# WKV time mixing followed by a top-8 routed expert feed-forward

A Trainium2 kernel in raw Bass, and a series of changes to it. Each change is traced through the code, then its result is given.

The kernel normalises 1024 tokens, runs a decayed softmax recurrence (WKV) as vector-engine scans, adds the result to the input, and sends it through a gated expert feed-forward with top-8 routing. Five engine programs run side by side and are ordered only by counting semaphores, several of which receive a starting increment so that the first wait passes. The first two units of two tiles each are mixed at start-up, while tile 4 (`early`, begun at start-up) and the three later tiles use slot 2 and are worked on between the expert steps of half 0. Each expert step projects into `g_ps` and `u_ps`, gates and weights the result into `t_sb`, splits it into `t_hi` and `t_lo`, and accumulates the down projection in `y_ps`. Weights are loaded into two slots in turn, and each half ends by transposing `y_sb` into `out_ps`, adding it to `x1` and storing.

## The inputs

The reference program's inputs, by name, type and shape:

~~~text
x: float32 [16, 64, 256]
ctx_2048: float32 [16, 64, 256]
L0_xattn_w: float32 [256]
L0_xattn_u: float32 [256]
L0_ffn_gate_w: float32 [256, 32]
L0_ffn_w_gate: float32 [32, 256, 96]
L0_ffn_w_up: float32 [32, 256, 96]
L0_ffn_w_down: float32 [32, 96, 256]
~~~

## The kernel

This version passes the check below. Parts that the changes do not touch are left out, as marked.

~~~python
from contextlib import ExitStack
import concourse.bass as bass
from concourse import mybir
F32 = mybir.dt.float32
F32R = mybir.dt.float32r
BF16 = mybir.dt.bfloat16
ALU = mybir.AluOpType
ACT = mybir.ActivationFunctionType
AX = mybir.AxisListType
P = 128
TOP = 8
EPS = 1e-5
START_MAX = -1e38
RESET = -2e38
NO_WEIGHT = -1e4
class Chain:
    def __init__(self, engine, sem):
        self.engine, self.sem, self.count, self.turn = engine, sem, 0, None
    def link(self, instruction):
        self.count += 1
        instruction.then_inc(self.sem, 1)
        at = self.count if self.turn is None else self.turn * self.per_turn + self.count
        self.engine.wait_ge(self.sem, at)
    def enter(self, turn, per_turn):
        self.turn, self.per_turn, self.entered = turn, per_turn, self.count
    def leave(self, turns):
        assert self.count - self.entered == self.per_turn, (self.count - self.entered, self.per_turn)
        self.count += (turns - 1) * self.per_turn
        self.turn = None
# ... lines 30 to 34 left out
def program(nc, x, ctx_in, decay, bonus, gate_w, w_gate, w_up, w_down, out):
    NB, S, C = x.shape
    E, _, INTER = w_gate.shape
    T = NB * S
    TILES = T // P
    HALF = T // 2
    HT = TILES // 2
    KT = C // P
    BPT = P // S
    NT = 2
    BK = NT * BPT * KT
    SP1 = S + 1
    CAP = 2 * (T * TOP // E)
    FT = E * INTER // P
    EG = 4
    GT = EG * INTER // P
    GF = EG * INTER
    GROUPS = E // EG
    assert GT * P == GF and CAP >= HALF and KT == 2 and GROUPS % 2 == 0
    PART = KT * GF
# ... lines 55 to 61 left out
    with ExitStack() as stack:
        def sb(name, shape, dt=F32):
            return stack.enter_context(nc.sbuf_tensor(name, shape, dt))
        def sem(name):
            return stack.enter_context(nc.semaphore(name))
# ... lines 67 to 91 left out
        PAIRS = BPT * KT
# ... lines 93 to 120 left out
        bank = [stack.enter_context(nc.psum_tensor(f"bank{i}", [P, 512], F32)) for i in range(8)]
# ... lines 122 to 141 left out
        k_ready, v_ready, steps_ready = sem("k_ready"), sem("v_ready"), sem("steps_ready")
        den_ready, inv_ready, e2v_ready = sem("den_ready"), sem("inv_ready"), sem("e2v_ready")
        expo_ready, fact_ready, mixed_ready, mixed_turned = sem("expo_ready"), sem("fact_ready"), sem("mixed_ready"), sem("mixed_turned")
        h_normed, h_turned, h_hi_ready, h_lo_ready = sem("h_normed"), sem("h_turned"), sem("h_hi_ready"), sem("h_lo_ready")
        logits_ready, max_ready, expd_ready = sem("logits_ready"), sem("max_ready"), sem("expd_ready")
        mask_ready, ranks_ready, parts_ready, parts_turned, route_ready = sem("mask_ready"), sem("ranks_ready"), sem("parts_ready"), sem("parts_turned"), sem("route_ready")
        ev_ready, h_lo_kept = sem("ev_ready"), sem("h_lo_kept")
        w_hi_ready, w_lo_ready = sem("w_hi_ready"), sem("w_lo_ready")
        w_turned, g_ready, u_ready, down_done = sem("w_turned"), sem("g_ready"), sem("u_ready"), sem("down_done")
        s_ready, t1_ready, t_ready, t_hi_ready, t_lo_ready = sem("s_ready"), sem("t1_ready"), sem("t_ready"), sem("t_hi_ready"), sem("t_lo_ready")
        y_done, y_copied, y_turned, out_ready = sem("y_done"), sem("y_copied"), sem("y_turned"), sem("out_ready")
        first_units = [Unit(n, NT * n, NT, n, (n, n + 3), False) for n in range(2)]
        LATER = HT
        def later(n):
            return Unit(n, n + 2, 1, 2, (n * 2, n * 2 + 1), True)
        early = Unit(2, HT, 1, 2, (2, 5), True)
        first_routed = Unit(0, 0, HT, 0, None, False)
        early_routed = Unit(1, HT, 1, 1, None, True)
        def later_routed(n):
            return Unit(n - 1, n + 2, 1, 1, None, True)
        ROUTED = 1 + LATER
        TURNS = GROUPS // 2
        STEPS = GROUPS * GT
        TURN_STEPS = 2 * GT
        def raw_parts(slot, part):
            r = raw[slot][:, part, :]
            if part < 2:
                return r.rearrange("p (e k i) -> p k e i", e=EG, k=KT)
            return r
# ... lines 171 to 178 left out
        def down_weight(w, slot, j, m):
            return w[slot][:, 2, j * C:(j + 1) * C].rearrange("p (c k) -> p k c", k=KT)[:, m, :]
        block = stack.enter_context(nc.Block())
        @block.sync
        def _(sp):
            for u in first_units:
                sp.dma_start(x_sb[:, u.tile:u.tile + NT, :], xt[:, u.tile:u.tile + NT, :]).then_inc(x_landed[u.n], 16)
            sp.dma_start(x_sb[:, HT:, :], xt[:, HT:, :]).then_inc(x_landed[2], 16)
            def load(slot, group):
                experts = bass.ds(group * EG, EG)
                for part, w in ((0, wg_dram), (1, wu_dram)):
                    sp.dma_start(raw[slot][:, part, :].rearrange("p (e n) -> p e n", e=EG),
                                 w[:, experts, :]).then_inc(raw_landed[slot], 16)
                sp.dma_start(raw[slot][:, 2, :].rearrange("p (n c) -> p n c", n=GT),
                             wd_dram[:, bass.ds(group * GT, GT), :]).then_inc(raw_landed[slot], 16)
            sp.dma_start(ctx_tile[:], ct[:, HT:HT + 1, :]).then_inc(tile_landed, 16)
            load(0, 0)
            load(1, 1)
            def load_context(n):
                sp.wait_ge(v_turned, n)
                sp.dma_start(ctx_tile[:], ct[:, bass.ds(n + 2, 1), :]).then_inc(tile_landed, 16)
            def reload(half, slot, it, group):
                done = it * 6 + (half * GROUPS + slot + 1) * 3
                sp.wait_ge(w_hi_ready, done)
                sp.wait_ge(w_lo_ready, done)
                load(slot, group)
            for half in range(2):
                with sp.Fori(0, TURNS - 1) as it:
                    if half == 0:
                        load_context(it + 3)
                    for slot in range(2):
                        reload(half, slot, it, it * 2 + (2 + slot))
                if half == 0:
                    for slot in range(2):
                        reload(half, slot, TURNS - 1, slot)
            for half in range(2):
                sp.wait_ge(out_ready, half + 1)
                tiles = slice(half * HT, (half + 1) * HT)
                sp.dma_start(ot[:, tiles, :], x1[:, tiles, :]).then_inc(out_stored, 16)
            sp.wait_ge(out_stored, 32)
        @block.gpsimd
        def _(pool):
            pool.sem_inc(t_lo_ready, 1)
            chain = Chain(pool, pool_chain)
            pool.memset(ident[:], 0.0)
            pool.memset(ident_bf[:], 0.0)
            pool.memset(expert3[:], 0.0)
            pool.memset(zeros_bf[:], 0.0)
            pool.memset(ones_bf[:], 1.0)
            chain.link(pool.memset(earlier[:], 1.0))
            pool.affine_select(out=ident[:], in_=ident[:], compare_op=ALU.not_equal, fill=1.0, base=0,
                               pattern=[[-1, P]], channel_multiplier=1).then_inc(consts_ready, 1)
            pool.affine_select(out=ident_bf[:], in_=ident_bf[:], compare_op=ALU.not_equal, fill=1.0, base=0,
# ... lines 232 to 266 left out
            for u in first_units:
                power(u, u.second_norm)
            state_values(early)
            new_values(early)
            split_low(0, 2, 0)
            power(early, early.second_norm)
            def product_low(n, k):
                pool.wait_ge(t_hi_ready, n + 2)
                pool.wait_ge(down_done, n + 1)
                pool.tensor_tensor(t_lo[k % 2][:], t_sb[:], t_hi[k % 2][:].bitcast(F32), ALU.subtract).then_inc(t_lo_ready, 1)
            def turn(half, it, front, back, final=False):
                for k in range(TURN_STEPS):
                    if front and k == 0:
                        power(front, front.first_norm)
                    product_low(it * TURN_STEPS + (half * STEPS + k), k)
                    if front and k == 5:
                        power(front, front.second_norm)
                    ahead = k // GT + 1
                    if ahead == 1 or not final:
                        split_low(ahead % 2, k % GT, it * 2 + (half * GROUPS + ahead))
                    if back and k == 0:
                        keep_low(back)
                    if front and k == 2:
                        state_values(front)
                        new_values(front)
# ... lines 292 to 294 left out
            with pool.Fori(0, TURNS - 1) as it:
                turn(1, it, None, None)
            turn(1, TURNS - 1, None, None, final=True)
        @block.scalar
        def _(act):
            act.dma_start(ctx_sb[:], ct[:, 0:HT, :]).then_inc(ctx_landed, 16)
            act.dma_start(decay_sb[:], decay.rearrange("(p k) -> p k", k=KT)).then_inc(small_landed, 16)
            act.dma_start(bonus_sb[:], bonus.rearrange("(p k) -> p k", k=KT)).then_inc(small_landed, 16)
            act.dma_start(gate_sb[:], gate_w.rearrange("(p k) e -> p k e", k=KT)).then_inc(small_landed, 16)
            act.wait_ge(small_landed, 48)
            nc.scalar.activation(gate_hi[:], gate_sb[:], ACT.Copy).then_inc(gate_hi_ready, 1)
            act.sem_inc(t_hi_ready, 1)
            act.sem_inc(silu_fetched, 1)
            chain = Chain(act, act_chain)
            def take(u, turned, at, pad, ready):
                act.wait_ge(turned, u.n + 1)
                to = pad[u.slot][:, :, 1:].rearrange("p (b k) s -> p k b s", k=KT)
                fr = at[u.slot][:, 0:KT * u.tiles * P].rearrange("p (k b s) -> p k b s", k=KT, s=S)
                nc.scalar.activation(to, fr, ACT.Copy).then_inc(ready, 1)
            def take_k(u):
                take(u, k_turned if u.slot < 2 else v_turned, k_ps, kpad, k_ready)
            def take_v(u):
                take(u, v_turned, v_ps, vpad, v_ready)
            def exps(u):
                act.wait_ge(expo_ready, u.n + 1)
                for pair, ready in ((1, steps_ready), (0, fact_ready)):
                    sign = 1.0
                    if u.slot < 2:
                        sign = -1.0
                        nc.scalar.activation(expo[u.slot][:, pair, :, 1:], diffs[u.slot][:, pair], ACT.Relu, scale=-1.0)
                        chain.link(nc.scalar.activation(expo[u.slot][:, pair + 2, :, 1:], diffs[u.slot][:, pair], ACT.Relu))
                    nc.scalar.activation(fact[u.slot][:, pair::2], expo[u.slot][:, pair::2], ACT.Exp, scale=sign).then_inc(ready, 1)
            def invert(u):
                act.wait_ge(den_ready, u.n + 1)
                inv = kpad[u.slot][:, :, 1:]
                chain.link(nc.scalar.activation(inv, diffs[u.slot][:, 1], ACT.Ln))
                nc.scalar.activation(inv, inv, ACT.Exp, scale=-1.0).then_inc(inv_ready, 1)
            def spread_experts():
                act.wait_ge(consts_ready, 2)
                nc.scalar.activation(spread[:], expert3[:, :, None].to_broadcast([3 * E, E, INTER]), ACT.Copy).then_inc(tables_ready, 1)
            def take_h(u):
                act.wait_ge(h_turned, u.n + 1)
                cols = u.tiles * P
                fr = h_ps[u.slot][:, 0:KT * cols].rearrange("p (k t) -> p k t", k=KT)
                if u.slot < 2:
                    at = u.tile * P
                    nc.scalar.activation(h_hi[:, :, at:at + cols], fr, ACT.Copy).then_inc(h_hi_ready, 1)
                else:
                    nc.scalar.activation(tile_hi[:], fr, ACT.Copy).then_inc(h_hi_ready, 1)
                    act.wait_ge(h_hi_ready, u.n + 1)
                    nc.scalar.activation(h_hi[:, :, bass.ds(u.tile * P, P)], tile_hi[:].bitcast(F32), ACT.Copy)
            def route_exps(u):
                act.wait_ge(max_ready, u.n + 1)
                for t in range(u.tiles):
                    last = nc.scalar.activation(expd[u.slot][:, t, :], logits_ps[u.slot][:, t * E:(t + 1) * E], ACT.Exp,
                                                bias=neg_max[u.slot][:, t:t + 1])
                last.then_inc(expd_ready, 1)
            def take_route(u):
                act.wait_ge(parts_turned, u.n + 1)
                cols = u.tiles * P
                fr = parts_ps[u.slot][0:3 * E, 0:cols]
                nc.scalar.activation(route[:, bass.ds(u.tile * P, cols)], fr, ACT.Copy).then_inc(route_ready, 1)
            def fetch_silu(n):
                act.wait_ge(silu_fetched, n + 1)
                nc.scalar.activation(table_out[:], table_in[:], ACT.Silu).then_inc(silu_fetched, 1)
            def split_high(slot, part, group):
                act.wait_ge(raw_landed[slot], group * 24 + (48 - slot * 24))
                if not isinstance(group, int) or group >= 2:
                    act.wait_ge(down_done, (group - 1) * GT + 2)
                nc.scalar.activation(split_view(whi, slot, part), raw_parts(slot, part), ACT.Copy).then_inc(w_hi_ready, 1)
            for stage in (take_k, take_v, exps):
                for u in first_units:
                    stage(u)
            take_k(early)
            take_v(early)
            for u in first_units:
                invert(u)
            split_high(0, 0, 0)
            spread_experts()
            for part in (1, 2):
                split_high(0, part, 0)
            for u in first_units:
                take_h(u)
            exps(early)
            route_exps(first_routed)
            def step(n, k, between=None):
                act.wait_ge(g_ready, n + 1)
                act.wait_ge(t1_ready, n + 1)
                nc.scalar.activation(s_sb[:], g_ps[k % 2][:], ACT.Silu).then_inc(s_ready, 1)
                if between:
                    between()
                act.wait_ge(t_ready, n + 2)
                act.wait_ge(down_done, n + 1)
                nc.scalar.activation(t_hi[k % 2][:], t_sb[:], ACT.Copy).then_inc(t_hi_ready, 1)
            def turn(half, it, front, back, routed, first_turn=False, final=False):
                def all_exps():
                    if back:
                        route_exps(routed)
                    if front:
                        exps(front)
                    fetch_silu(it * 2)
                beside = {2: all_exps}
                if first_turn:
                    beside[0] = lambda: take_route(first_routed)
                if half == 0 and not first_turn:
                    fetch_silu(it * 2 - 1)
                for k in range(TURN_STEPS):
                    step(it * TURN_STEPS + (half * STEPS + k), k, beside.get(k) if half == 0 else None)
                    if back and k == 0:
                        take_h(back)
                    if front and k == 1:
                        take_k(front)
                        take_v(front)
                    ahead = k // GT + 1
                    if ahead == 1 or not final:
                        split_high(ahead % 2, k % GT, it * 2 + (half * GROUPS + ahead))
                    if back and k == TURN_STEPS - 1:
                        take_route(routed)
            def take_y(half):
                act.wait_ge(y_done, half + 1)
                if half:
                    act.wait_ge(y_turned, half)
                nc.scalar.activation(y_sb[:, 0, :], y_ps[0][:], ACT.Copy).then_inc(y_copied, 1)
            turn(0, 0, later(3), later(2), later_routed(2), first_turn=True)
            with act.Fori(1, TURNS - 1) as it:
                turn(0, it, later(it + 3), later(it + 2), later_routed(it + 2))
            turn(0, TURNS - 1, None, later(TURNS + 1), later_routed(TURNS + 1))
            take_y(0)
            with act.Fori(0, TURNS - 1) as it:
                turn(1, it, None, None, None)
            turn(1, TURNS - 1, None, None, None, final=True)
            take_y(1)
        @block.tensor
        def _(pe):
            def turn_kv(u):
                if u is first_units[0]:
                    pe.wait_ge(consts_ready, 1)
                pe.wait_ge(k_normed, u.n + 1)
                if u.slot < 2:
                    context = ctx_sb[:, u.tile:u.tile + u.tiles, :]
                else:
                    pe.wait_ge(tile_landed, (u.n - 1) * 16)
                    if u is not early:
                        pe.wait_ge(h_normed, u.n)
                    context = ctx_tile[:]
                for to, src, turned in ((k_ps[u.slot], normed[u.slot][:], k_turned), (v_ps[u.slot], context, v_turned)):
                    if turned is v_turned and u.slot < 2:
                        pe.wait_ge(ctx_landed, 16)
                    for t in range(u.tiles):
                        rows = src[:, t, :].rearrange("p (c k) -> p k c", k=KT)
                        for k in range(KT):
                            at = (k * u.tiles + t) * P
                            last = nc.tensor.transpose(to[:, at:at + P], rows[:, k, :], ident[:])
                    last.then_inc(turned, 1)
            def turn_mixed(u):
                pe.wait_ge(mixed_ready, u.n + 1)
                for t in range(u.tiles):
                    for k in range(KT):
                        at = (t * KT + k) * P
                        last = nc.tensor.transpose(mixed_ps[u.slot][:, at:at + P],
                                                   mixed[u.slot][:, (k * u.tiles + t) * P:(k * u.tiles + t + 1) * P], ident[:])
                last.then_inc(mixed_turned, 1)
            def turn_h(u):
                pe.wait_ge(h_normed, u.n + 1)
                if u.slot == 2:
                    pe.wait_ge(route_ready, u.n - 1)
                for t in range(u.tiles):
                    rows = normed[u.slot][:, t, :].rearrange("p (c k) -> p k c", k=KT)
                    for k in range(KT):
                        at = (k * u.tiles + t) * P
                        last = nc.tensor.transpose(h_ps[u.slot][:, at:at + P], rows[:, k, :], ident[:])
                last.then_inc(h_turned, 1)
            def logits(u):
                if u is first_routed:
                    pe.wait_ge(gate_ready, 1)
                for t in range(u.tiles):
                    if t % NT == 0:
                        pe.wait_ge(h_hi_ready, u.n + (t // NT + 1 if u is first_routed else 2))
                        pe.wait_ge(h_lo_ready, u.n + (t // NT + 1 if u is first_routed else 2))
                    if u is first_routed:
                        cols = slice((u.tile + t) * P, (u.tile + t + 1) * P)
                        hi, lo = h_hi[:, :, cols], h_lo[:, :, cols]
                    else:
                        hi, lo = tile_hi[:], tile_lo[:]
                    terms = [(a, b, k) for k in range(KT) for a, b in ((hi, gate_hi), (hi, gate_lo), (lo, gate_hi))]
                    for n, (a, b, k) in enumerate(terms):
                        last = nc.tensor.matmul(logits_ps[u.slot][:, t * E:(t + 1) * E], a[:, k, :], b[:, k, :],
                                                start=(n == 0), stop=(n == len(terms) - 1))
                last.then_inc(logits_ready, 1)
            def ranks(u):
                pe.wait_ge(mask_ready, u.n + 1)
                if u is first_routed:
                    pe.wait_ge(consts_ready, 2)
                to = ranks_ps[u.slot]
                if u.capped:
                    for t in range(u.tiles):
                        for s in range(t + 1):
                            nc.tensor.matmul(to[:, t * E:(t + 1) * E], (earlier if s == t else ones_bf)[:], mask[u.slot][:, s, :],
                                             start=(s == 0), stop=(s == t))
                for s in range(u.tiles):
                    last = nc.tensor.matmul(to[:, u.tiles * E:(u.tiles + 1) * E], ones_bf[:], mask[u.slot][:, s, :],
                                            start=(s == 0), stop=(s == u.tiles - 1))
                last.then_inc(ranks_ready, 1)
            def turn_parts(u):
                pe.wait_ge(parts_ready, u.n + 1)
                to = parts_ps[u.slot]
                for t in range(u.tiles):
                    last = nc.tensor.transpose(to[0:3 * E, t * P:(t + 1) * P], parts[u.slot][:, t, :], ident_bf[:])
                last.then_inc(parts_turned, 1)
            def project(n, half, part, slot, j, odd, group):
                tokens = slice(half * HALF, (half + 1) * HALF)
                ps, ready = ((g_ps[odd], g_ready), (u_ps, u_ready))[part]
                if part == 1:
                    pe.wait_ge(t_ready, n + 1)
                elif not isinstance(n, int) or n >= 2:
                    pe.wait_ge(s_ready, n - 1)
                if j == 0:
                    pe.wait_ge(w_hi_ready, group * 3 + (part + 1))
                    pe.wait_ge(w_lo_ready, group * 3 + (part + 1))
                terms = [(w, h, k) for k in range(KT) for w, h in ((whi, h_hi), (whi, h_lo), (wlo, h_hi))]
                for i, (w, h, k) in enumerate(terms):
                    last = nc.tensor.matmul(ps[:], up_weight(w, slot, part, k, j), h[:, k, tokens],
                                            start=(i == 0), stop=(i == len(terms) - 1))
                last.then_inc(ready, 1)
            def weights(n, half, tile):
                pe.wait_ge(t1_ready, n + 1)
                nc.tensor.matmul(w_ps[:], spread[:].rearrange("p e i -> p (e i)")[:, bass.ds(tile * P, P)],
                                 route[:, half * HALF:(half + 1) * HALF], start=True, stop=True).then_inc(w_turned, 1)
            def down(n, slot, j, odd, group):
                if j == 0:
                    pe.wait_ge(w_hi_ready, group * 3 + 3)
                    pe.wait_ge(w_lo_ready, group * 3 + 3)
                pe.wait_ge(t_hi_ready, n + 2)
                for m in range(KT):
                    nc.tensor.matmul(y_ps[m][:], down_weight(whi, slot, j, m), t_hi[odd][:], start=False, stop=False)
                    nc.tensor.matmul(y_ps[m][:], down_weight(wlo, slot, j, m), t_hi[odd][:], start=False, stop=False)
                pe.wait_ge(t_lo_ready, n + 2)
                for m in range(KT):
                    last = nc.tensor.matmul(y_ps[m][:], down_weight(whi, slot, j, m), t_lo[odd][:], start=False, stop=False)
                last.then_inc(down_done, 1)
            def start_sums():
                for m in range(KT):
                    nc.tensor.matmul(y_ps[m][:], zeros_bf[:, 0:P], zeros_bf[:], start=True, stop=False)
            def end_sums():
                for m in range(KT):
                    last = nc.tensor.matmul(y_ps[m][:], zeros_bf[:, 0:P], zeros_bf[:], start=False, stop=True)
                last.then_inc(y_done, 1)
            def turn_output(half):
                pe.wait_ge(y_copied, 2 * (half + 1))
                if half:
                    pe.wait_ge(out_ready, half)
                for t in range(HT):
                    to = out_ps[t // 2]
                    for k in range(KT):
                        at = ((t % 2) * KT + k) * P
                        last = nc.tensor.transpose(to[:, at:at + P], y_sb[:, k, t * P:(t + 1) * P], ident[:])
                last.then_inc(y_turned, 1)
            def turn(half, it, front, back, routed, first_turn=False, last_turn=False):
                for k in range(TURN_STEPS):
                    n = it * TURN_STEPS + (half * STEPS + k)
                    slot, j = k // GT, k % GT
                    if half or not first_turn or k:
                        project(n, half, 1, slot, j, k % 2, it * 2 + (half * GROUPS + slot))
                    if first_turn and k == 0:
                        pe.wait_ge(route_ready, ROUTED if half else 1)
                        if half == 0:
                            pe.wait_ge(tables_ready, 1)
                    weights(n, half, it * TURN_STEPS + k)
                    if front and k == 1:
                        turn_kv(front)
                    if back and k == 1:
                        logits(routed)
                    if back and k == 3:
                        ranks(routed)
                    if front and k == 5:
                        turn_mixed(front)
                    if back and k == 5:
                        turn_parts(routed)
                    if k < TURN_STEPS - 1 or not last_turn:
                        project(n + 1, half, 0, (k + 1) // GT % 2, (k + 1) % GT, (k + 1) % 2,
                                it * 2 + (half * GROUPS + (k + 1) // GT))
                    elif half == 0:
                        pe.wait_ge(h_lo_kept, LATER)
                        project(n + 1, 1, 0, 0, 0, 0, GROUPS)
                    if first_turn and half == 0 and k == 0:
                        turn_mixed(early)
                    if k > 0:
                        down(n - 1, (k - 1) // GT, (k - 1) % GT, (k - 1) % 2, it * 2 + (half * GROUPS + (k - 1) // GT))
                    elif not first_turn:
                        down(n - 1, 1, GT - 1, 1, None)
                    else:
                        if half:
                            turn_output(0)
                        start_sums()
                    if back and k == 0:
                        turn_h(back)
            pe.sem_inc(down_done, 2)
            for u in (*first_units, early):
                turn_kv(u)
            for stage in (turn_mixed, turn_h):
                for u in first_units:
                    stage(u)
            logits(first_routed)
            project(0, 0, 0, 0, 0, 0, 0)
            ranks(first_routed)
            project(0, 0, 1, 0, 0, 0, 0)
            turn_parts(first_routed)
            turn(0, 0, later(3), later(2), later_routed(2), first_turn=True)
            with pe.Fori(1, TURNS - 1) as it:
                turn(0, it, later(it + 3), later(it + 2), later_routed(it + 2))
            turn(0, TURNS - 1, None, later(TURNS + 1), later_routed(TURNS + 1), last_turn=True)
            down(STEPS - 1, 1, GT - 1, 1, None)
            end_sums()
            turn(1, 0, None, None, None, first_turn=True)
            with pe.Fori(1, TURNS - 1) as it:
                turn(1, it, None, None, None)
            turn(1, TURNS - 1, None, None, None, last_turn=True)
            down(2 * STEPS - 1, 1, GT - 1, 1, None)
# ... lines 613 to 615 left out
        def _(dve):
# ... lines 617 to 628 left out
            def settle():
                dve.sem_inc(settled, 1)
# ... lines 631 to 633 left out
            def norm_stats(u, src):
# ... lines 635 to 639 left out
                link(last)
                nc.vector.tensor_scalar(var[u.slot][:], mv[u.slot][:, :, 1], EPS, None, ALU.add).then_inc(var_ready, 1)
            def norm_apply(u, src, ready, norm):
                dve.wait_ge(rstd_ready, norm + 1)
# ... lines 644 to 647 left out
            def stats_x(u):
                dve.wait_ge(x_landed[u.slot], 16)
                norm_stats(u, x_sb)
            def norm_x(u):
                norm_apply(u, x_sb, k_normed, u.first_norm)
# ... lines 653 to 660 left out
            def flat(a):
                return a.rearrange("p b s -> p (b s)")
            def exponents(u):
                dve.wait_ge(k_ready, u.n + 1)
                bk = u.tiles * BPT * KT
                k_, o_ = kpad[u.slot][:], opad[u.slot][:]
                link(nc.vector.tensor_tensor_scan(flat(o_), flat(decays[:, 0:bk, :]), flat(k_), 0.0, ALU.add, ALU.max))
                for k in range(KT):
                    now = k_.rearrange("p (b k) s -> p b k s", k=KT)[:, :, k, 1:]
                    was = o_.rearrange("p (b k) s -> p b k s", k=KT)[:, :, k, 0:S]
                    d = diffs[u.slot][:].rearrange("p q (b k) s -> p q b k s", k=KT)
                    nc.vector.scalar_tensor_tensor(out=d[:, 0, :, k, :], in0=now, scalar=bonus_sb[:, k:k + 1], in1=was,
                                                   op0=ALU.add, op1=ALU.subtract)
                    last = nc.vector.scalar_tensor_tensor(out=d[:, 1, :, k, :], in0=was, scalar=decay_sb[:, k:k + 1], in1=now,
                                                          op0=ALU.add, op1=ALU.subtract)
                if u.slot < 2:
                    last.then_inc(expo_ready, 1)
                    return
                link(last)
                nc.vector.tensor_scalar(expo[u.slot][:, 0:2, :, 1:], diffs[u.slot][:], 0.0, None, ALU.min)
                nc.vector.tensor_scalar(expo[u.slot][:, 2:4, :, 1:], diffs[u.slot][:], -1.0, 0.0,
                                        ALU.mult, ALU.min).then_inc(expo_ready, 1)
            def state_q(u):
                dve.wait_ge(steps_ready, u.n + 1)
                e, a2, a, e2 = (fact[u.slot][:, q] for q in range(4))
                den = diffs[u.slot][:, 1]
                link(nc.vector.tensor_tensor_scan(flat(state[u.slot][:, 1]), flat(a2), flat(e2), 0.0, ALU.mult, ALU.add))
                dve.wait_ge(fact_ready, u.n + 1)
                link(nc.vector.tensor_tensor(den, a[:, :, 1:], state[u.slot][:, 1, :, 0:S], ALU.mult))
                last = nc.vector.tensor_tensor(den, den, e[:, :, 1:], ALU.add)
                if u.slot < 2:
                    last.then_inc(den_ready, 1)
                else:
                    link(last)
            def state_p(u):
                _, a2, a, _ = (fact[u.slot][:, q] for q in range(4))
                num, den = (diffs[u.slot][:, q] for q in range(2))
                if u.slot == 2:
                    nc.vector.reciprocal(den, den)
                dve.wait_ge(e2v_ready, u.n + 1)
                link(nc.vector.tensor_tensor_scan(flat(state[u.slot][:, 0]), flat(a2), flat(ev2[u.slot][:]), 0.0, ALU.mult, ALU.add))
                link(nc.vector.tensor_tensor(num, a[:, :, 1:], state[u.slot][:, 0, :, 0:S], ALU.mult))
            def mix(u):
                dve.wait_ge(ev_ready, u.n + 1)
                num, den = (diffs[u.slot][:, q] for q in range(2))
                link(nc.vector.tensor_tensor(num, num, opad[u.slot][:, :, 1:], ALU.add))
                if u.slot < 2:
                    dve.wait_ge(inv_ready, u.n + 1)
                    r, near = kpad[u.slot][:, :, 1:], vpad[u.slot][:, :, 1:]
                    link(nc.vector.tensor_tensor(near, den, r, ALU.mult))
                    link(nc.vector.scalar_tensor_tensor(out=den, in0=near, scalar=2.0, in1=r, op0=ALU.subtract, op1=ALU.mult))
                by_token = lambda v: v.rearrange("p (b k) s -> p b k s", k=KT)
                y = mixed[u.slot][:].rearrange("p (k b s) -> p b k s", k=KT, s=S)
                nc.vector.tensor_tensor(y, by_token(num), by_token(den), ALU.mult).then_inc(mixed_ready, 1)
            def add_mixed(u):
                dve.wait_ge(mixed_turned, u.n + 1)
                for t in range(u.tiles):
# ... lines 718 to 722 left out
                norm_stats(u, x1)
            def norm_h(u):
                norm_apply(u, x1, h_normed, u.second_norm)
            def h_low(u):
                dve.wait_ge(h_hi_ready, u.n + 1)
                cols = slice(u.tile * P, (u.tile + u.tiles) * P) if u.slot < 2 else None
                fr = h_ps[u.slot][:, 0:KT * u.tiles * P].rearrange("p (k t) -> p k t", k=KT)
                hi, lo = (h_hi[:, :, cols], h_lo[:, :, cols]) if u.slot < 2 else (tile_hi[:], tile_lo[:])
                nc.vector.tensor_tensor(lo, fr, hi.bitcast(F32), ALU.subtract).then_inc(h_lo_ready, 1)
            def largest(u):
                dve.wait_ge(logits_ready, u.n + 1)
                n = slice(0, u.tiles)
                lg = logits_ps[u.slot][:, 0:u.tiles * E].rearrange("p (n e) -> p n e", e=E)
                nc.vector.tensor_reduce(neg_max[u.slot][:, n], lg, AX.X, ALU.max, negate=True).then_inc(max_ready, 1)
            def choose(u):
                dve.wait_ge(expd_ready, u.n + 1)
                settle()
                n = slice(0, u.tiles)
                for t in range(u.tiles):
                    last = nc.vector.max(top[u.slot][:, t, :], expd[u.slot][:, t, :])
                link_settled(last)
                for t in range(u.tiles):
                    nc.vector.match_replace(out=replaced[u.slot][:, t, :], in_to_replace=top[u.slot][:, t, :],
                                            in_values=expd[u.slot][:, t, :], imm_value=-1.0)
                link(nc.vector.reduce_sum(top_sum[u.slot][:, 0, n], top[u.slot][:, n, :], AX.X))
                nc.vector.reciprocal(top_sum[u.slot][:, 1, n], top_sum[u.slot][:, 0, n])
                nc.vector.tensor_scalar(mask[u.slot][:, n, :], replaced[u.slot][:, n, :], 0.0, None, ALU.is_lt).then_inc(mask_ready, 1)
                dve.wait_ge(mask_ready, u.n + 1)
                for t in range(u.tiles):
                    last = nc.vector.scalar_tensor_tensor(out=wts[u.slot][:, t, :], in0=expd[u.slot][:, t, :],
                                                          scalar=top_sum[u.slot][:, 1, t:t + 1], in1=mask[u.slot][:, t, :],
                                                          op0=ALU.mult, op1=ALU.mult)
                link(last)
            def weigh(u):
                dve.wait_ge(ranks_ready, u.n + 1)
                s, n = u.slot, slice(0, u.tiles)
# ... lines 759 to 769 left out
                nc.vector.tensor_tensor(part[2], rest[s][:, n, :], part[1], ALU.subtract).then_inc(parts_ready, 1)
            for stage in (stats_x, norm_x):
                for u in first_units:
                    stage(u)
            tables()
            for u in first_units:
                exponents(u)
            stats_x(early)
            norm_x(early)
            for stage in (state_q, state_p, mix):
                for u in first_units:
                    stage(u)
            for stage in (add_mixed, norm_h):
                for u in first_units:
                    stage(u)
            for u in first_units:
                h_low(u)
            exponents(early)
            state_q(early)
            largest(first_routed)
            state_p(early)
            choose(first_routed)
            weigh(first_routed)
            mix(early)
            def step(n, k):
                dve.wait_ge(w_turned, n + 1)
                dve.wait_ge(s_ready, n + 1)
                dve.wait_ge(t_ready, n + 1)
                nc.vector.tensor_tensor(t1_sb[:], w_ps[:], s_sb[:], ALU.mult).then_inc(t1_ready, 1)
                dve.wait_ge(t1_ready, n + 2)
                dve.wait_ge(u_ready, n + 1)
                dve.wait_ge(t_hi_ready, n + 1)
                dve.wait_ge(t_lo_ready, n + 1)
                nc.vector.tensor_tensor(t_sb[:], u_ps[:], t1_sb[:], ALU.mult).then_inc(t_ready, 1)
            def turn(half, it, front, back, routed, first_turn=False):
                beside = {0: [(stats_x, front), (h_low, back), (norm_x, front)],
                          1: [(largest, routed), (exponents, front)], 2: [(choose, routed), (state_q, front)],
                          3: [(state_p, front)], 4: [(mix, front), (weigh, routed)], 5: [(add_mixed, front), (norm_h, front)]}
                if first_turn:
                    beside[0] = [(add_mixed, early), (norm_h, early)] + beside[0]
                for k in range(TURN_STEPS):
                    step(it * TURN_STEPS + (half * STEPS + k), k)
                    for stage, u in beside.get(k, []):
                        if u:
                            stage(u)
            LINKS = 22
            def take_y(half):
                dve.wait_ge(y_done, half + 1)
                if half:
                    dve.wait_ge(y_turned, half)
                nc.vector.tensor_copy(y_sb[:, 1, :], y_ps[1][:]).then_inc(y_copied, 1)
            def add_output(half):
                dve.wait_ge(y_turned, half + 1)
                for t in range(HT):
                    at = half * HT + t
                    y = out_ps[t // 2][:, (t % 2) * C:(t % 2 + 1) * C].rearrange("p (k c) -> p c k", k=KT)
                    rows = x1[:, at, :].rearrange("p (c k) -> p c k", k=KT)
                    last = nc.vector.tensor_tensor(rows, rows, y, ALU.add)
                last.then_inc(out_ready, 1)
            turn(0, 0, later(3), later(2), later_routed(2), first_turn=True)
            with dve.Fori(0, TURNS - 2) as again:
                chain.enter(again, LINKS)
                turn(0, again + 1, later(again + 4), later(again + 3), later_routed(again + 3))
            chain.leave(TURNS - 2)
            turn(0, TURNS - 1, None, later(TURNS + 1), later_routed(TURNS + 1))
            take_y(0)
            turn(1, 0, None, None, None)
            add_output(0)
            with dve.Fori(1, TURNS) as it:
                turn(1, it, None, None, None)
            take_y(1)
            add_output(1)
_INS = ['x', 'ctx_2048', 'L0_xattn_w', 'L0_xattn_u', 'L0_ffn_gate_w', 'L0_ffn_w_gate', 'L0_ffn_w_up', 'L0_ffn_w_down']
_OUTS = [((16, 64, 256), 'float32')]
def kernel(**inputs):
# ... lines 845 to 850 left out
    for name in _INS:
        a = _np.ascontiguousarray(inputs[name])
        arrays[f"in_{name}_dram"] = a
        args.append(nc.dram_tensor(f"in_{name}_dram", a.shape, _mybir.dt.from_np(a.dtype), kind="ExternalInput").ap())
    for i, (shape, dtype) in enumerate(_OUTS):
        dt = _mybir.dt.from_np(_np.dtype(dtype))
        args.append(nc.dram_tensor(f"out_{i}_dram", shape, dt, kind="ExternalOutput").ap())
# ... lines 858 to 862 left out
~~~

## The check

Each version is built for the chip and then run in the instruction-level simulator with its race detector on. The run must end, and the outputs must be finite and agree with the reference within bounds. A version can fail by a data race (a PSUM bank conflict among them), a semaphore race, a deadlock, NaN or inf, wrong values, a read of memory that it has not written, or a refusal by the build. The simulator fills memory that was never written with NaN and refuses most reads of bytes that still belong to an earlier tile.

## Change 1, to the kernel above

~~~diff
--- before.py
+++ after.py
@@ -274,6 +274,7 @@
                 pool.wait_ge(t_hi_ready, n + 2)
                 pool.wait_ge(down_done, n + 1)
                 pool.tensor_tensor(t_lo[k % 2][:], t_sb[:], t_hi[k % 2][:].bitcast(F32), ALU.subtract).then_inc(t_lo_ready, 1)
+            pool.sem_inc(t_lo_ready, 1)
             def turn(half, it, front, back, final=False):
                 for k in range(TURN_STEPS):
                     if front and k == 0:
@@ -303,8 +304,6 @@
             act.dma_start(gate_sb[:], gate_w.rearrange("(p k) e -> p k e", k=KT)).then_inc(small_landed, 16)
             act.wait_ge(small_landed, 48)
             nc.scalar.activation(gate_hi[:], gate_sb[:], ACT.Copy).then_inc(gate_hi_ready, 1)
-            act.sem_inc(t_hi_ready, 1)
-            act.sem_inc(silu_fetched, 1)
             chain = Chain(act, act_chain)
             def take(u, turned, at, pad, ready):
                 act.wait_ge(turned, u.n + 1)
@@ -377,6 +376,8 @@
                 take_h(u)
             exps(early)
             route_exps(first_routed)
+            act.sem_inc(t_hi_ready, 1)
+            act.sem_inc(silu_fetched, 1)
             def step(n, k, between=None):
                 act.wait_ge(g_ready, n + 1)
                 act.wait_ge(t1_ready, n + 1)
~~~

The change adds `pool.sem_inc(t_lo_ready, 1)` after `product_low` in the pool program and moves the scalar engine's increments of `t_hi_ready` and `silu_fetched` to just after `route_exps(first_routed)`. Two things are to be checked: whether each wait on `t_lo_ready` implies that the `product_low` it stands for has finished, and whether the moved increments still come before every wait that needs them.

The pool program keeps its first line, `pool.sem_inc(t_lo_ready, 1)`, so with the added line `t_lo_ready` starts at 2. Each `product_low` adds one when its subtraction completes, which makes the count 3 after `product_low(0)`. `down` reads `t_lo[odd]` behind `pe.wait_ge(t_lo_ready, n + 2)`. For n = 0 that asks for 2, and the two starting increments supply it. The other waits of `down(0)`, on `w_hi_ready`, `w_lo_ready` and `t_hi_ready`, do not count `product_low`. The read of `t_lo[0]` is unordered with its write.

The vector engine's `dve.wait_ge(t_lo_ready, n + 1)` is loosened too: `step(1)` may overwrite `t_sb` before `product_low(0)` has read it. That fault begins at n = 1, one index above `down(0)`.

The moved increments follow `route_exps(first_routed)`, which waits for `max_ready` 1 from `largest(first_routed)`, traced ahead of the vector engine's first `step`. They also precede the scalar engine's own `fetch_silu(0)`. No wait is starved, and the version fails by the data race on `t_lo[0]`.

Verdict: it fails with a data race.

Result: the version failed with a data race.

~~~text
RaceCondition: Single-core race (core 0)
READ(t_lo0) without proper synchronization with prior op WRITE(t_lo0) which is Pool instruction #35, but this READ is only synchronized with Pool instructions through #34.
Prior Instruction I-279 :  PL TensorTensor wait:S[down_done]>=R[Pool_tmp_276] out=[dt.float32r@t_lo0_set:[[512, 128], [1, 512]]] in=[dt.float32@t_sb_set:[[512, 128], [1, 512]], dt.float32@t_hi0_set:[[512, 128], [1, 512]]] op=AluOpType.subtract  update:S[t_lo_ready]++1
Current Instruction I-1176 :  PE Matmult wait:S[t_lo_ready]>=2 out=[dt.float32@bank0_set:[[512, 128], [1, 512]]] in=[dt.float32r@t_lo0_set:[[512, 128], [1, 512]], dt.float32r@whi0_set+1536:[[2304, 128], [2, 128]]] start_tensor_calc=False stop_tensor_calc=False tile_size=(128, 128) tile_position=(0, 0) 
~~~

## Change 2, to the kernel above

~~~diff
--- before.py
+++ after.py
@@ -218,7 +218,6 @@
             sp.wait_ge(out_stored, 32)
         @block.gpsimd
         def _(pool):
-            pool.sem_inc(t_lo_ready, 1)
             chain = Chain(pool, pool_chain)
             pool.memset(ident[:], 0.0)
             pool.memset(ident_bf[:], 0.0)
@@ -274,6 +273,7 @@
                 pool.wait_ge(t_hi_ready, n + 2)
                 pool.wait_ge(down_done, n + 1)
                 pool.tensor_tensor(t_lo[k % 2][:], t_sb[:], t_hi[k % 2][:].bitcast(F32), ALU.subtract).then_inc(t_lo_ready, 1)
+            pool.sem_inc(t_lo_ready, 1)
             def turn(half, it, front, back, final=False):
                 for k in range(TURN_STEPS):
                     if front and k == 0:
@@ -303,8 +303,6 @@
             act.dma_start(gate_sb[:], gate_w.rearrange("(p k) e -> p k e", k=KT)).then_inc(small_landed, 16)
             act.wait_ge(small_landed, 48)
             nc.scalar.activation(gate_hi[:], gate_sb[:], ACT.Copy).then_inc(gate_hi_ready, 1)
-            act.sem_inc(t_hi_ready, 1)
-            act.sem_inc(silu_fetched, 1)
             chain = Chain(act, act_chain)
             def take(u, turned, at, pad, ready):
                 act.wait_ge(turned, u.n + 1)
@@ -312,7 +310,7 @@
                 fr = at[u.slot][:, 0:KT * u.tiles * P].rearrange("p (k b s) -> p k b s", k=KT, s=S)
                 nc.scalar.activation(to, fr, ACT.Copy).then_inc(ready, 1)
             def take_k(u):
-                take(u, k_turned if u.slot < 2 else v_turned, k_ps, kpad, k_ready)
+                take(u, k_turned, k_ps, kpad, k_ready)
             def take_v(u):
                 take(u, v_turned, v_ps, vpad, v_ready)
             def exps(u):
@@ -377,6 +375,8 @@
                 take_h(u)
             exps(early)
             route_exps(first_routed)
+            act.sem_inc(t_hi_ready, 1)
+            act.sem_inc(silu_fetched, 1)
             def step(n, k, between=None):
                 act.wait_ge(g_ready, n + 1)
                 act.wait_ge(t1_ready, n + 1)
@@ -576,8 +576,6 @@
                     elif half == 0:
                         pe.wait_ge(h_lo_kept, LATER)
                         project(n + 1, 1, 0, 0, 0, 0, GROUPS)
-                    if first_turn and half == 0 and k == 0:
-                        turn_mixed(early)
                     if k > 0:
                         down(n - 1, (k - 1) // GT, (k - 1) % GT, (k - 1) % 2, it * 2 + (half * GROUPS + (k - 1) // GT))
                     elif not first_turn:
@@ -596,6 +594,7 @@
                     stage(u)
             logits(first_routed)
             project(0, 0, 0, 0, 0, 0, 0)
+            turn_mixed(early)
             ranks(first_routed)
             project(0, 0, 1, 0, 0, 0, 0)
             turn_parts(first_routed)
@@ -785,12 +784,14 @@
             for u in first_units:
                 h_low(u)
             exponents(early)
-            state_q(early)
             largest(first_routed)
-            state_p(early)
             choose(first_routed)
             weigh(first_routed)
+            state_q(early)
+            state_p(early)
             mix(early)
+            add_mixed(early)
+            norm_h(early)
             def step(n, k):
                 dve.wait_ge(w_turned, n + 1)
                 dve.wait_ge(s_ready, n + 1)
@@ -801,12 +802,10 @@
                 dve.wait_ge(t_hi_ready, n + 1)
                 dve.wait_ge(t_lo_ready, n + 1)
                 nc.vector.tensor_tensor(t_sb[:], u_ps[:], t1_sb[:], ALU.mult).then_inc(t_ready, 1)
-            def turn(half, it, front, back, routed, first_turn=False):
+            def turn(half, it, front, back, routed):
                 beside = {0: [(stats_x, front), (h_low, back), (norm_x, front)],
                           1: [(largest, routed), (exponents, front)], 2: [(choose, routed), (state_q, front)],
                           3: [(state_p, front)], 4: [(mix, front), (weigh, routed)], 5: [(add_mixed, front), (norm_h, front)]}
-                if first_turn:
-                    beside[0] = [(add_mixed, early), (norm_h, early)] + beside[0]
                 for k in range(TURN_STEPS):
                     step(it * TURN_STEPS + (half * STEPS + k), k)
                     for stage, u in beside.get(k, []):
@@ -826,11 +825,10 @@
                     rows = x1[:, at, :].rearrange("p (c k) -> p c k", k=KT)
                     last = nc.vector.tensor_tensor(rows, rows, y, ALU.add)
                 last.then_inc(out_ready, 1)
-            turn(0, 0, later(3), later(2), later_routed(2), first_turn=True)
-            with dve.Fori(0, TURNS - 2) as again:
-                chain.enter(again, LINKS)
-                turn(0, again + 1, later(again + 4), later(again + 3), later_routed(again + 3))
-            chain.leave(TURNS - 2)
+            with dve.Fori(0, TURNS - 1) as it:
+                chain.enter(it, LINKS)
+                turn(0, it, later(it + 3), later(it + 2), later_routed(it + 2))
+            chain.leave(TURNS - 1)
             turn(0, TURNS - 1, None, later(TURNS + 1), later_routed(TURNS + 1))
             take_y(0)
             turn(1, 0, None, None, None)
~~~

The change moves the starting increments, makes `take_k` always wait on `k_turned`, reorders the work on `early`, and folds the vector engine's first turn into its loop. Two things are to be checked: whether `turn_mixed(early)` and `ranks(first_routed)` can both complete given where `weigh(first_routed)` and `mix(early)` stand, and whether `k_turned` alone makes `k_ps[2]` safe to read.

On the tensor engine `turn_mixed(early)` now precedes `ranks(first_routed)` and waits for `mixed_ready` 3 from `mix(early)`. On the vector engine `mix(early)` follows `weigh(first_routed)`, which waits for `ranks_ready` 1 from `ranks(first_routed)`. That circle is a deadlock, but `turn_kv(early)` and `take_k(early)` run ahead of it.

`turn_kv(early)` ends its K transposes with `k_turned` 3 and, with no wait between, writes V into `v_ps[2]`. There are eight banks. `y_ps[0]`, `y_ps[1]`, both `g_ps`, `u_ps` and `w_ps` are 512-column outputs live together: six full banks. `logits(routed)` writes right after `turn_kv(front)` without waiting for `take_k` or `take_v`, so it needs a seventh. `k_ps[2]` and `v_ps[2]`, 256 columns each, share the eighth.

The removed `v_turned` wait put the scalar read behind the V transposes. With `k_turned` the read can meet them in that bank. The Trainium skill's PSUM page states that a TensorE write and a ScalarE read of one bank and quadrant collide even on disjoint columns.

Verdict: it fails with a data race.

Result: the version failed with a data race.

~~~text
PsumBankConflict: PSUM bank conflict (core 0): Activation READ(bank5) and the earlier PE WRITE(bank5) both use PSUM bank 5, partitions 0-31, and nothing orders them: the earlier instruction is PE instruction #20 and engine Activation is only synchronized with PE instructions through #18. Two engines may not access one 2048-byte PSUM bank within the same 32-partition quadrant at the same time, reads included and whether or not their bytes overlap (here partitions 0-127 on PE and 0-127 on Activation): the bank is one single-ported RAM per partition and the hardware does not arbitrate. On trn2 the NEFF runs to completion and NRT reports TRAINIUM_NC_ERROR_TYPE_PSUM_COLLISION (NRT_EXEC_COMPLETED_WITH_ERR, code 1004), a colliding read can return corrupted data and a colliding Activation or DVE write is mostly dropped; measured for every pairing of a PE write, an Activation read or write and a DVE read or write in one block, clean across quadrants and across banks. Order the two with a semaphore wait, or put them on different banks. (neuron-cc's scheduler fences such pairs, in a pass concourse does not run; Tile serializes the accesses to each PSUM bank.)
[cut]
~~~

## Change 3, to the kernel above

~~~diff
--- before.py
+++ after.py
@@ -776,7 +776,10 @@
                 exponents(u)
             stats_x(early)
             norm_x(early)
-            for stage in (state_q, state_p, mix):
+            state_q(first_units[0])
+            exponents(early)
+            state_q(first_units[1])
+            for stage in (state_p, mix):
                 for u in first_units:
                     stage(u)
             for stage in (add_mixed, norm_h):
~~~

The change splits the vector engine's `state_q` stage for the first units and inserts a call of `exponents(early)` between its two calls. Two things are to be checked: whether `expo_ready` rises once per unit, so that each `exps` wait stands for its own unit's data, and whether `k_ready` can reach the count that the inserted call awaits, given the scalar engine's order.

`exponents` runs for both first units, then for `early` at the inserted line, and again for `early` after the `h_low` loop, where the old call remains. Each call raises `expo_ready` once: 3 after the inserted call, 4 after the old one. `exps(early)` waits for 3, so the inserted call alone releases it, and it raises `fact_ready` to 3.

`opad[2]` first receives the scan in `exponents(early)`. Later `mix` waits on `ev_ready` and adds `opad[u.slot][:, :, 1:]` to the numerator. The denominator is a·q + e, so this addend is e·v, and `fact_ready` releases e. The refill of `opad[2]` is therefore free to run while the second scan, whose own wait is `k_ready` 3, writes the same buffer. Nothing orders the two writes: a data race.

`k_ready` does reach 3. `take_k(early)` needs `v_turned` 3, which follows `norm_x(early)`, and on the scalar engine it stands ahead of `invert`, the first stage that needs `state_q(first_units[1])`. No circle forms there.

Verdict: it fails with a data race.

Result: the version failed with a data race.

~~~text
RaceCondition: Single-core race (core 0)
WRITE(opad2) without proper synchronization with prior op WRITE(opad2) which is DVE instruction #99, but this WRITE is only synchronized with DVE instructions through #96.
Prior Instruction I-2494 : DVE TensorScalarPtr wait:S[k_ready]>=3 out=[dt.float32@opad2_set:[[260, 128], [1, 260]]] in=[dt.float32@decays_set:[[520, 128], [1, 260]], 0, dt.float32@kpad2_set:[[260, 128], [1, 260]]] op0=AluOpType.add reverse0=False op1=AluOpType.max reverse1=False apply_transpose=False is_tensor_scalar_addr=False is_scalar_tensor_tensor=True is_tensor_tensor_scan=True negate_second_output=False  update:S[dve_chain]++1
[cut]
~~~

## Change 4, to the kernel above

~~~diff
--- before.py
+++ after.py
@@ -377,6 +377,8 @@
                 take_h(u)
             exps(early)
             route_exps(first_routed)
+            act.sem_inc(t_hi_ready, 1)
+            act.sem_inc(silu_fetched, 1)
             def step(n, k, between=None):
                 act.wait_ge(g_ready, n + 1)
                 act.wait_ge(t1_ready, n + 1)
~~~

The change adds an increment of `t_hi_ready` and one of `silu_fetched` on the scalar engine, after `route_exps(first_routed)`. Two things are to be checked: whether the `t_hi_ready` waits in `down`, `product_low` and the vector `step` each imply that the intended write of `t_hi` has finished, and whether the `silu_fetched` wait in `fetch_silu` implies that the previous fetch has finished.

The scalar program already holds `act.sem_inc(t_hi_ready, 1)` and `act.sem_inc(silu_fetched, 1)` near its start, so both counts now begin at 2. The scalar `step` adds one to `t_hi_ready` when its copy into `t_hi[k % 2]` completes. `product_low(0)` waits for `t_hi_ready` 2 and `down_done` 1. The two starting increments give the first, and `pe.sem_inc(down_done, 2)` gives the second. The pool engine may thus read `t_hi[0]` with no order against the scalar copy of step 0: a data race.

`down(0)` and the vector engine's `step(1)` also wait for `t_hi_ready` 2, which no longer counts that copy. But `logits(routed)` ahead of `down(0)` waits for `h_hi_ready` 3, and `step(1)` waits for `s_ready` 2, both raised by scalar instructions that follow the copy.

`fetch_silu(n)` waits for `silu_fetched` n + 1, now reached after n - 1 fetches, so that wait no longer implies that the previous fetch is complete. `fetch_silu(1)` lies in the turn with `it` = 1, while `product_low(0)` belongs to the first step of the first turn, so `t_hi[0]` is met first.

Verdict: it fails with a data race.

Result: the version failed with a data race.

~~~text
RaceCondition: Single-core race (core 0)
READ(t_hi0) without proper synchronization with prior op WRITE(t_hi0) which is Activation instruction #42, but this READ is only synchronized with Activation instructions through #41.
Prior Instruction I-598 : ACT Activation wait:S[down_done]>=1 out=[dt.float32r@t_hi0_set:[[512, 128], [1, 512]]] in=[dt.float32@t_sb_set:[[512, 128], [1, 512]], 0, 1, 0] func=ActivationFunctionType.Copy  update:S[t_hi_ready]++1
Current Instruction I-278 :  PL TensorTensor wait:S[down_done]>=R[Pool_tmp_275] out=[dt.float32r@t_lo0_set:[[512, 128], [1, 512]]] in=[dt.float32@t_sb_set:[[512, 128], [1, 512]], dt.float32@t_hi0_set:[[512, 128], [1, 512]]] op=AluOpType.subtract  update:S[t_lo_ready]++1
~~~

## Change 5, to the kernel above

This one passes the check and is taken as given; later changes start from it.

~~~diff
--- before.py
+++ after.py
@@ -362,11 +362,14 @@
                 if not isinstance(group, int) or group >= 2:
                     act.wait_ge(down_done, (group - 1) * GT + 2)
                 nc.scalar.activation(split_view(whi, slot, part), raw_parts(slot, part), ACT.Copy).then_inc(w_hi_ready, 1)
-            for stage in (take_k, take_v, exps):
+            for stage in (take_k, take_v):
                 for u in first_units:
                     stage(u)
+            exps(first_units[0])
             take_k(early)
             take_v(early)
+            exps(first_units[1])
+            exps(early)
             for u in first_units:
                 invert(u)
             split_high(0, 0, 0)
@@ -375,7 +378,6 @@
                 split_high(0, part, 0)
             for u in first_units:
                 take_h(u)
-            exps(early)
             route_exps(first_routed)
             def step(n, k, between=None):
                 act.wait_ge(g_ready, n + 1)
@@ -532,6 +534,9 @@
                 for m in range(KT):
                     last = nc.tensor.matmul(y_ps[m][:], down_weight(whi, slot, j, m), t_lo[odd][:], start=False, stop=False)
                 last.then_inc(down_done, 1)
+            def keep_clock(count):
+                for i in range(count):
+                    nc.tensor.matmul(bank[7][:], zeros_bf[:, 0:P], zeros_bf[:], start=(i == 0), stop=(i == count - 1))
             def start_sums():
                 for m in range(KT):
                     nc.tensor.matmul(y_ps[m][:], zeros_bf[:, 0:P], zeros_bf[:], start=True, stop=False)
@@ -555,6 +560,8 @@
                     slot, j = k // GT, k % GT
                     if half or not first_turn or k:
                         project(n, half, 1, slot, j, k % 2, it * 2 + (half * GROUPS + slot))
+                    if back and first_turn and k == 1:
+                        turn_h(back)
                     if first_turn and k == 0:
                         pe.wait_ge(route_ready, ROUTED if half else 1)
                         if half == 0:
@@ -570,14 +577,14 @@
                         turn_mixed(front)
                     if back and k == 5:
                         turn_parts(routed)
-                    if k < TURN_STEPS - 1 or not last_turn:
+                    if half == 0 and first_turn and k == 0:
+                        keep_clock(5)
+                    elif k < TURN_STEPS - 1 or not last_turn:
                         project(n + 1, half, 0, (k + 1) // GT % 2, (k + 1) % GT, (k + 1) % 2,
                                 it * 2 + (half * GROUPS + (k + 1) // GT))
                     elif half == 0:
                         pe.wait_ge(h_lo_kept, LATER)
                         project(n + 1, 1, 0, 0, 0, 0, GROUPS)
-                    if first_turn and half == 0 and k == 0:
-                        turn_mixed(early)
                     if k > 0:
                         down(n - 1, (k - 1) // GT, (k - 1) % GT, (k - 1) % 2, it * 2 + (half * GROUPS + (k - 1) // GT))
                     elif not first_turn:
@@ -586,19 +593,27 @@
                         if half:
                             turn_output(0)
                         start_sums()
-                    if back and k == 0:
+                    if back and k == 0 and not first_turn:
                         turn_h(back)
             pe.sem_inc(down_done, 2)
             for u in (*first_units, early):
                 turn_kv(u)
-            for stage in (turn_mixed, turn_h):
-                for u in first_units:
-                    stage(u)
+            pe.wait_ge(inv_ready, 1)
+            keep_clock(8)
+            turn_mixed(first_units[0])
+            keep_clock(6)
+            turn_mixed(first_units[1])
+            keep_clock(21)
+            turn_h(first_units[0])
+            turn_h(first_units[1])
+            keep_clock(7)
             logits(first_routed)
             project(0, 0, 0, 0, 0, 0, 0)
+            project(0, 0, 1, 0, 0, 0, 0)
             ranks(first_routed)
-            project(0, 0, 1, 0, 0, 0, 0)
+            project(1, 0, 0, 0, 1, 1, 0)
             turn_parts(first_routed)
+            turn_mixed(early)
             turn(0, 0, later(3), later(2), later_routed(2), first_turn=True)
             with pe.Fori(1, TURNS - 1) as it:
                 turn(0, it, later(it + 3), later(it + 2), later_routed(it + 2))
@@ -692,11 +707,11 @@
                     last.then_inc(den_ready, 1)
                 else:
                     link(last)
+            def invert(u):
+                nc.vector.reciprocal(diffs[u.slot][:, 1], diffs[u.slot][:, 1])
             def state_p(u):
                 _, a2, a, _ = (fact[u.slot][:, q] for q in range(4))
-                num, den = (diffs[u.slot][:, q] for q in range(2))
-                if u.slot == 2:
-                    nc.vector.reciprocal(den, den)
+                num = diffs[u.slot][:, 0]
                 dve.wait_ge(e2v_ready, u.n + 1)
                 link(nc.vector.tensor_tensor_scan(flat(state[u.slot][:, 0]), flat(a2), flat(ev2[u.slot][:]), 0.0, ALU.mult, ALU.add))
                 link(nc.vector.tensor_tensor(num, a[:, :, 1:], state[u.slot][:, 0, :, 0:S], ALU.mult))
@@ -776,16 +791,19 @@
                 exponents(u)
             stats_x(early)
             norm_x(early)
-            for stage in (state_q, state_p, mix):
+            state_q(first_units[0])
+            exponents(early)
+            state_q(first_units[1])
+            for stage in (state_p, mix):
                 for u in first_units:
                     stage(u)
             for stage in (add_mixed, norm_h):
                 for u in first_units:
                     stage(u)
+            state_q(early)
             for u in first_units:
                 h_low(u)
-            exponents(early)
-            state_q(early)
+            invert(early)
             largest(first_routed)
             state_p(early)
             choose(first_routed)
@@ -804,7 +822,7 @@
             def turn(half, it, front, back, routed, first_turn=False):
                 beside = {0: [(stats_x, front), (h_low, back), (norm_x, front)],
                           1: [(largest, routed), (exponents, front)], 2: [(choose, routed), (state_q, front)],
-                          3: [(state_p, front)], 4: [(mix, front), (weigh, routed)], 5: [(add_mixed, front), (norm_h, front)]}
+                          3: [(invert, front), (state_p, front)], 4: [(mix, front), (weigh, routed)], 5: [(add_mixed, front), (norm_h, front)]}
                 if first_turn:
                     beside[0] = [(add_mixed, early), (norm_h, early)] + beside[0]
                 for k in range(TURN_STEPS):
~~~

## Change 6, on top of change 5

~~~diff
--- before.py
+++ after.py
@@ -149,7 +149,8 @@
         w_hi_ready, w_lo_ready = sem("w_hi_ready"), sem("w_lo_ready")
         w_turned, g_ready, u_ready, down_done = sem("w_turned"), sem("g_ready"), sem("u_ready"), sem("down_done")
         s_ready, t1_ready, t_ready, t_hi_ready, t_lo_ready = sem("s_ready"), sem("t1_ready"), sem("t_ready"), sem("t_hi_ready"), sem("t_lo_ready")
-        y_done, y_copied, y_turned, out_ready = sem("y_done"), sem("y_copied"), sem("y_turned"), sem("out_ready")
+        y_copied = [sem(f"y_copied{k}") for k in range(KT)]
+        y_done, y_turned, out_ready = sem("y_done"), sem("y_turned"), sem("out_ready")
         first_units = [Unit(n, NT * n, NT, n, (n, n + 3), False) for n in range(2)]
         LATER = HT
         def later(n):
@@ -211,11 +212,11 @@
                 if half == 0:
                     for slot in range(2):
                         reload(half, slot, TURNS - 1, slot)
-            for half in range(2):
-                sp.wait_ge(out_ready, half + 1)
-                tiles = slice(half * HT, (half + 1) * HT)
+            for quarter in range(4):
+                sp.wait_ge(out_ready, quarter + 1)
+                tiles = slice(quarter * NT, (quarter + 1) * NT)
                 sp.dma_start(ot[:, tiles, :], x1[:, tiles, :]).then_inc(out_stored, 16)
-            sp.wait_ge(out_stored, 32)
+            sp.wait_ge(out_stored, 64)
         @block.gpsimd
         def _(pool):
             pool.sem_inc(t_lo_ready, 1)
@@ -415,8 +416,10 @@
             def take_y(half):
                 act.wait_ge(y_done, half + 1)
                 if half:
-                    act.wait_ge(y_turned, half)
-                nc.scalar.activation(y_sb[:, 0, :], y_ps[0][:], ACT.Copy).then_inc(y_copied, 1)
+                    act.wait_ge(y_turned, 2)
+                for q in range(2):
+                    cols = slice(q * NT * P, (q + 1) * NT * P)
+                    nc.scalar.activation(y_sb[:, 0, cols], y_ps[0][:, cols], ACT.Copy).then_inc(y_copied[0], 1)
             turn(0, 0, later(3), later(2), later_routed(2), first_turn=True)
             with act.Fori(1, TURNS - 1) as it:
                 turn(0, it, later(it + 3), later(it + 2), later_routed(it + 2))
@@ -545,19 +548,23 @@
                     last = nc.tensor.matmul(y_ps[m][:], zeros_bf[:, 0:P], zeros_bf[:], start=False, stop=True)
                 last.then_inc(y_done, 1)
             def turn_output(half):
-                pe.wait_ge(y_copied, 2 * (half + 1))
                 if half:
-                    pe.wait_ge(out_ready, half)
-                for t in range(HT):
-                    to = out_ps[t // 2]
+                    pe.wait_ge(out_ready, 2)
+                for q in range(2):
                     for k in range(KT):
-                        at = ((t % 2) * KT + k) * P
-                        last = nc.tensor.transpose(to[:, at:at + P], y_sb[:, k, t * P:(t + 1) * P], ident[:])
-                last.then_inc(y_turned, 1)
+                        pe.wait_ge(y_copied[k], half * 2 + q + 1)
+                    for t in range(NT):
+                        for k in range(KT):
+                            at, token = (t * KT + k) * P, (q * NT + t) * P
+                            last = nc.tensor.transpose(out_ps[q][:, at:at + P], y_sb[:, k, token:token + P], ident[:])
+                    last.then_inc(y_turned, 1)
             def turn(half, it, front, back, routed, first_turn=False, last_turn=False):
                 for k in range(TURN_STEPS):
                     n = it * TURN_STEPS + (half * STEPS + k)
                     slot, j = k // GT, k % GT
+                    final = half == 1 and last_turn and k == TURN_STEPS - 1
+                    if final:
+                        weights(n, half, it * TURN_STEPS + k)
                     if half or not first_turn or k:
                         project(n, half, 1, slot, j, k % 2, it * 2 + (half * GROUPS + slot))
                     if back and first_turn and k == 1:
@@ -566,7 +573,8 @@
                         pe.wait_ge(route_ready, ROUTED if half else 1)
                         if half == 0:
                             pe.wait_ge(tables_ready, 1)
-                    weights(n, half, it * TURN_STEPS + k)
+                    if not final:
+                        weights(n, half, it * TURN_STEPS + k)
                     if front and k == 1:
                         turn_kv(front)
                     if back and k == 1:
@@ -834,16 +842,18 @@
             def take_y(half):
                 dve.wait_ge(y_done, half + 1)
                 if half:
-                    dve.wait_ge(y_turned, half)
-                nc.vector.tensor_copy(y_sb[:, 1, :], y_ps[1][:]).then_inc(y_copied, 1)
+                    dve.wait_ge(y_turned, 2)
+                for q in range(2):
+                    cols = slice(q * NT * P, (q + 1) * NT * P)
+                    nc.vector.tensor_copy(y_sb[:, 1, cols], y_ps[1][:, cols]).then_inc(y_copied[1], 1)
             def add_output(half):
-                dve.wait_ge(y_turned, half + 1)
-                for t in range(HT):
-                    at = half * HT + t
-                    y = out_ps[t // 2][:, (t % 2) * C:(t % 2 + 1) * C].rearrange("p (k c) -> p c k", k=KT)
-                    rows = x1[:, at, :].rearrange("p (c k) -> p c k", k=KT)
-                    last = nc.vector.tensor_tensor(rows, rows, y, ALU.add)
-                last.then_inc(out_ready, 1)
+                for q in range(2):
+                    dve.wait_ge(y_turned, half * 2 + q + 1)
+                    for t in range(NT):
+                        y = out_ps[q][:, t * C:(t + 1) * C].rearrange("p (k c) -> p c k", k=KT)
+                        rows = x1[:, half * HT + q * NT + t, :].rearrange("p (c k) -> p c k", k=KT)
+                        last = nc.vector.tensor_tensor(rows, rows, y, ALU.add)
+                    last.then_inc(out_ready, 1)
             turn(0, 0, later(3), later(2), later_routed(2), first_turn=True)
             with dve.Fori(0, TURNS - 2) as again:
                 chain.enter(again, LINKS)
~~~

The change handles the output in quarters, gives `y_copied` one semaphore per `k`, and puts `weights` before the up projection in the last step. Two things are to be checked: whether the new counts on `y_copied`, `y_turned` and `out_ready` cover each reuse of `y_ps`, `y_sb` and `out_ps`, and whether `w_ps` is free when the moved `weights` writes it.

`y_copied[0]` is raised only by the scalar engine and `y_copied[1]` only by the vector engine, once per 256-column piece, so `half * 2 + q + 1` names that engine's own piece. By its end `turn_output(0)` has awaited 2 on both, and `start_sums()`, which rewrites `y_ps`, follows it. `y_turned` is 2 once half 0's transposes are complete, and both `take_y(1)` wait for 2 before rewriting `y_sb`. `out_ready` is 2 once `add_output(0)` has read both `out_ps`, and `turn_output(1)` waits for 2. Each `out_ps[q]` spans 4 × 128 = 512 columns, a bank of its own, so filling one while the other is read is safe. Neither is a bank of `y_ps`, which `start_sums()` rewrites before `add_output(0)` reads `out_ps`, so the first transposes may run beside the second copies. The four stores wait for 1 to 4 and total 64.

`weights` carries its wait, `t1_ready` n + 1, along. `step(n)` waits for n + 2 after its own increment, so n + 1 means that the `t1_sb` product of `step(n - 1)`, the previous read of `w_ps`, has finished. `project` waits for `t_ready` n + 1, a later product of that same step, so no circle forms. `if not final` keeps one write per step.

Verdict: it passes the check.

Result: the version passed the check.
